# A change to a kernel

A Trainium2 kernel in Tile for eight cores. Each change is traced through the code before it is run; then its result is given, and at the end why.

## The inputs

From the reference program:

~~~python
kernel_name = 'mk_flamingo_gated_d2_seqx_r4_5016f5'
~~~

The reference program's inputs, by name, type and shape, before any split over the cores:

~~~text
x: bfloat16 [8, 256, 512]
ctx_2048: bfloat16 [8, 256, 512]
g_xattn: bfloat16 [2]
g_ffn: bfloat16 [2]
L0_xattn_Wh: bfloat16 [4, 128, 128]
L0_xattn_wg_w: bfloat16 [512, 512]
L0_xattn_wo_w: bfloat16 [512, 512]
L0_xattn_gn_gamma: bfloat16 [512]
L0_xattn_gn_beta: bfloat16 [512]
L0_ffn_W_up: bfloat16 [512, 512]
L0_ffn_W_down: bfloat16 [512, 512]
L0_ffn_W_gate: bfloat16 [8, 512]
L0_ffn_W_expert: bfloat16 [512, 512]
L1_ffn_w_gate: bfloat16 [512, 64]
L1_ffn_w_shared_up: bfloat16 [512, 256]
L1_ffn_w_shared_down: bfloat16 [128, 512]
L1_ffn_w_up: bfloat16 [64, 512, 128]
L1_ffn_w_down: bfloat16 [64, 64, 512]
~~~

## The kernel

This version passes the check below.

~~~python
from contextlib import ExitStack
import ml_dtypes
import numpy as np
import concourse.bass as bass
from concourse import mybir
BF = mybir.dt.bfloat16
HF = mybir.dt.float16
F32 = mybir.dt.float32
ALU = mybir.AluOpType
ACT = mybir.ActivationFunctionType
AX = mybir.AxisListType
NC8 = [list(range(8))]
D = 512
NE = 64
NPAIR = 33
GUARD_ENGINES = (mybir.EngineType.PE, mybir.EngineType.Activation, mybir.EngineType.DVE)
SC = float(1.0 / np.sqrt(32.0))
def input_shard_spec():
    return {"x": (None, ("core_a", "core_b", "hbm"), None)}
def _tables():
    S, H = 256, 4
    gam = 1.0 - 2.0 ** (-5.0 - np.arange(H, dtype=np.float64))
    idx = np.arange(S, dtype=np.float64)
    expo = idx[None, :] - idx[:, None]
    Dm = np.where(expo[None] <= 0, gam[:, None, None] ** expo[None], 0.0)
    Dn = Dm / np.sqrt(Dm.sum(-1))[:, None, :]
    Dn = Dn / np.sqrt(128.0)
    dn = np.zeros((8, 128, 256), np.float32)
    for c in range(8):
        dn[c] = Dn[:, 32 * c : 32 * c + 32, :].reshape(128, 256)
    pre = np.zeros((8, 4, 2, 8, 256), np.float32)
    b = np.arange(8)
    for c in range(8):
        for half in range(2):
            bp = 4 * half + np.arange(4)
            for R in range(8):
                m = (bp[:, None] < b[None, :]) | ((bp[:, None] == b[None, :]) & (R < c))
                pre[c, :, half, R, :] = np.repeat(m.astype(np.float32), 32, axis=1)
    p = np.arange(128)
    tri = ((p[:, None] < p[None, :]) & (p[:, None] // 32 == p[None, :] // 32)).astype(np.float32)
    bind = (p[:, None] // 32 == np.arange(4)[None, :]).astype(np.float32)
    return dn, pre, tri, bind
def kernel(tc, ins, outs):
    nc = tc.nc
    V, S, G, PE, SY = nc.vector, nc.scalar, nc.gpsimd, nc.tensor, nc.sync
    dn, pre, tri, bind = _tables()
    bf = ml_dtypes.bfloat16
    dn_d = nc.inline_tensor(dn, name="dn_tab")
    pre_d = nc.inline_tensor(pre.astype(bf), name="pre_tab")
    cst_d = nc.inline_tensor(np.concatenate([np.eye(128, dtype=np.float32), tri, bind], axis=1).astype(bf), name="cst_tab")
    idh_d = nc.inline_tensor(np.eye(128, dtype=np.float16), name="idh_tab")
    pid = nc.sync.partition_id()
    S.preload_act_table_set("exp_and_others")
    with ExitStack() as st:
        pool = st.enter_context(tc.sbuf_pool(name="sb", bufs=1))
        work = st.enter_context(tc.sbuf_pool(name="wk", bufs=2))
        ps = st.enter_context(tc.psum_pool(name="ps", bufs=2))
        psu = st.enter_context(tc.psum_pool(name="psu", bufs=4))
        acc = st.enter_context(tc.psum_pool(name="acc", bufs=1))
        dram = st.enter_context(tc.tile_pool(name="dr", bufs=1, space=bass.MemoryType.DRAM))
        stA = st.enter_context(ExitStack())
        pa_ = stA.enter_context(tc.sbuf_pool(name="sba", bufs=1))
        nbank = [0]
        def bank(dt=F32, n=512, name="bk"):
            nbank[0] += 1
            if nbank[0] % 3 == 0:
                return ps.tile([128, n], dt, name=name, tag="bk")
            return psu.tile([128, n], dt, name=name, tag="up")
        def small_bank(dt=F32, n=512, name="bk"):
            return ps.tile([128, n], dt, name=name, tag="bk")
        def big_bank(name):
            return psu.tile([128, 512], F32, name=name, tag="up")
        def evac2(out, in_, n):
            V.tensor_copy(out[:, 0 : n // 2], in_[:, 0 : n // 2])
            S.copy(out[:, n // 2 : n], in_[:, n // 2 : n])
        warm = pa_.tile([128, D], BF, name="warm")
        V.memset(warm[:], 0.0)
        def warm_up(n, src=None, out=None):
            lhsT = warm[:, 0:128] if src is None else ident
            src = warm[:] if src is None else src
            out = acc.tile([128, D], F32, name="pwarm", tag="y1")[:] if out is None else out
            for _ in range(n):
                PE.matmul(out=out, lhsT=lhsT, rhs=src, start=True, stop=True)
        cst = pool.tile([128, 260], BF, name="cst")
        idh = pool.tile([128, 128], HF, name="idh")
        xb = pa_.tile([128, 2, D], BF, name="xb")
        ctx = pa_.tile([128, 16, D], BF, name="ctx")
        wh = pa_.tile([128, 4, 128], BF, name="wh")
        wg = pa_.tile([128, 4, D], BF, name="wg")
        wo = pa_.tile([128, 4, D], BF, name="wo")
        wup = pa_.tile([128, 4, D], BF, name="wup")
        wdn = pa_.tile([128, 4, D], BF, name="wdn")
        wex = pa_.tile([128, 4, D], BF, name="wex")
        wgt = pa_.tile([8, D], BF, name="wgt")
        kz = pool.tile([128, 2, 4, D], BF, name="kz")
        cown = pool.tile([128, 2, D], BF, name="cown")
        dnm = pa_.tile([128, 256], F32, name="dnm")
        prem = pool.tile([4, 2, 8, 256], BF, name="prem")
        gam = pa_.tile([128, D], BF, name="gam")
        bet = pa_.tile([128, D], BF, name="bet")
        gates = pool.tile([128, 4], BF, name="gates")
        wgate1 = pool.tile([128, 4, NE], BF, name="wgate1")
        wsu = pool.tile([128, 4, 256], BF, name="wsu")
        wup1 = pool.tile([128, NE, 4, 128], BF, name="wup1")
        def ktile(w):
            return w[:, :].rearrange("(k p) d -> p k d", p=128)
        def bcast(v, n):
            return v[:].rearrange("(o n) -> o n", o=1).to_broadcast([128, n])
        SY.dma_start(out=xb[:], in_=ins["x"][:, :, :].rearrange("b j d -> (b j) d").rearrange("(t p) d -> p t d", p=128))
        SY.dma_start(out=idh[:], in_=idh_d[:, :])
        SY.dma_start(out=gates[:, 0:2], in_=bcast(ins["g_xattn"], 2))
        SY.dma_start(out=gates[:, 2:4], in_=bcast(ins["g_ffn"], 2))
        SY.dma_start(out=cst[:], in_=cst_d[:, :])
        SY.dma_start(out=wh[:], in_=ins["L0_xattn_Wh"][:, :, :].rearrange("h d e -> d h e"))
        cf = ins["ctx_2048"][:, :, :].rearrange("b s d -> (b s) d").rearrange("(q p) d -> p q d", p=128)
        for i in range(4):
            SY.dma_start(out=ctx[:, 4 * i : 4 * i + 4, :], in_=cf[:, 4 * i : 4 * i + 4, :])
        for T in range(2):
            SY.dma_start(out=cown[:, T, :], in_=ins["ctx_2048"][4 * T : 4 * T + 4, bass.ds(pid * 32, 32), :])
        SY.dma_start(out=dnm[:], in_=dn_d[bass.ds(pid, 1), :, :].rearrange("o p t -> (o p) t"))
        SY.dma_start(out=wg[:], in_=ktile(ins["L0_xattn_wg_w"]))
        SY.dma_start(out=gam[:], in_=bcast(ins["L0_xattn_gn_gamma"], D))
        SY.dma_start(out=bet[:], in_=bcast(ins["L0_xattn_gn_beta"], D))
        SY.dma_start(out=wo[:], in_=ktile(ins["L0_xattn_wo_w"]))
        SY.dma_start(out=wup[:], in_=ktile(ins["L0_ffn_W_up"]))
        SY.dma_start(out=wdn[:], in_=ktile(ins["L0_ffn_W_down"]))
        SY.dma_start(out=wex[:], in_=ktile(ins["L0_ffn_W_expert"]))
        SY.dma_start(out=wgt[:], in_=ins["L0_ffn_W_gate"][:, :])
        SY.dma_start(out=wgate1[:], in_=ins["L1_ffn_w_gate"][:, :].rearrange("(p k) e -> p k e", k=4))
        SY.dma_start(out=prem[:], in_=pre_d[bass.ds(pid, 1), :, :, :, :].rearrange("o b h r t -> (o b) h r t"))
        SY.dma_start(out=wsu[:], in_=ins["L1_ffn_w_shared_up"][:, :].rearrange("(p k) e -> p k e", k=4))
        upv = ins["L1_ffn_w_up"][:, :, :].rearrange("e (p k) h -> p e k h", k=4)
        for i in range(8):
            SY.dma_start(out=wup1[:, 8 * i : 8 * i + 8, :, :], in_=upv[:, 8 * i : 8 * i + 8, :, :])
        ident = cst[:, 0:128]
        trim = cst[:, 128:256]
        bindm = cst[:, 256:260]
        order = st.enter_context(ExitStack())
        order.enter_context(tc.manual_schedule(engines={mybir.EngineType.PE, mybir.EngineType.Activation, mybir.EngineType.DVE, mybir.EngineType.Pool}))
        nhalf = pool.tile([128, 2], F32, name="nhalf")
        G.memset(nhalf[:], -0.5)
        one4 = pool.tile([4, 1], BF, name="one4")
        G.memset(one4[:], 1.0)
        v1 = pool.tile([128, 4, 8, 33], BF, name="v1")
        G.memset(v1[:, :, :, 32:33], 1.0)
        warm_up(9)
        class Norm:
            def __init__(self, src, eps, name):
                self.src, self.eps = src, eps
                self.st6 = work.tile([128, 6], F32, name=name + "s")
                self.mv = work.tile([128, 2], F32, name=name + "m")
                self.rs = work.tile([128, 1], F32, name=name + "r")
            def stats(self):
                V.bn_stats(out=self.st6[:], in_=self.src)
            def rstd(self):
                V.bn_aggr(out=self.mv[:], in_=self.st6[:])
                V.tensor_scalar(out=self.rs[:], in0=self.mv[:, 1:2], scalar1=self.eps, scalar2=None, op0=ALU.add)
                G.tensor_tensor(out=self.rs[:], in0=self.rs[:], in1=nhalf[:, 0:1], op=ALU.pow)
            def apply(self, out):
                V.tensor_scalar(out=out, in0=self.src, scalar1=self.mv[:, 0:1], scalar2=self.rs[:], op0=ALU.subtract, op1=ALU.mult)
        def flip(src, bk, strided=False, name="ptt"):
            pt = bk(HF, 1024, name)
            for k in range(4):
                a = src[:, k::4] if strided else src[:, k * 128 : (k + 1) * 128]
                PE.transpose(out=pt[:, k * 128 : k * 128 + 128], in_=a, identity=idh[:])
            return pt
        def flat(t):
            return t.rearrange("p a b -> p (a b)")
        T2 = range(2)
        xT1 = pa_.tile([128, 2, 4, 128], HF, name="xT1")
        n1 = [Norm(xb[:, T, :], 1e-5, "l1") for T in T2]
        xn1 = [work.tile([128, D], HF, name="xn") for T in T2]
        for T in T2:
            n1[T].stats()
        for T in T2:
            n1[T].rstd()
        pw = bank(BF, 1024, "pw")
        whT = pa_.tile([128, 4, 128], BF, name="whT")
        for h in range(4):
            PE.transpose(out=pw[:, h * 128 : h * 128 + 128], in_=wh[:, h, :], identity=ident)
        S.copy(flat(whT[:]), pw[:, 0:512])
        for T in T2:
            n1[T].apply(xn1[T][:])
        pt = [flip(xn1[T], bank) for T in T2]
        pm = bank()
        mh = pa_.tile([128, 4, 128], BF, name="mh")
        for h in range(4):
            PE.matmul(out=pm[:, h * 128 : h * 128 + 128], lhsT=whT[:, h, :], rhs=whT[:, h, :], start=True, stop=True)
        evac2(flat(xT1[:, 0]), pt[0], 512)
        evac2(flat(mh[:]), pm, 512)
        evac2(flat(xT1[:, 1]), pt[1], 512)
        for T in T2:
            G.memset(kz[:, T], 0.0)
        for T in T2:
            for g4 in range(4):
                sl = slice(32 * g4, 32 * g4 + 32)
                G.tensor_copy(kz[sl, T, g4, :], cown[sl, T, :])
        ksq = [work.tile([128, D], BF, name="sq") for T in T2]
        for T in T2:
            G.tensor_tensor(out=ksq[T][:], in0=cown[:, T, :], in1=cown[:, T, :], op=ALU.mult)
        warm_up(4, flat(whT[:]))
        qT = pa_.tile([128, 4, 256], BF, name="qT")
        for T in T2:
            pq = bank()
            for h in range(4):
                PE.matmul(out=pq[:, h * 128 : h * 128 + 128], lhsT=mh[:, h, :], rhs=xT1[:, T, h, :], start=True, stop=True)
            V.tensor_copy(qT[:, 0:2, T * 128 : T * 128 + 128], pq[:, 0:256].rearrange("p (h t) -> p h t", h=2))
            S.copy(qT[:, 2:4, T * 128 : T * 128 + 128], pq[:, 256:512].rearrange("p (h t) -> p h t", h=2))
        ctxT = pa_.tile([128, 4, 8, 256], BF, name="ctxT")
        psc = acc.tile([128, 256], F32, name="psc", tag="y0")
        def scores(b):
            for h in range(4):
                PE.matmul(
                    out=psc[32 * h : 32 * h + 32, :], lhsT=qT[:, h, b * 32 : b * 32 + 32], rhs=ctxT[:, h, b, :],
                    start=b == 0, stop=b == 7, tile_position=(0, 32 * h),
                )
        for b in range(8):
            pt = bank(BF, 1024, "ptc")
            for h in range(4):
                for th in range(2):
                    PE.transpose(
                        out=pt[:, h * 256 + th * 128 : h * 256 + th * 128 + 128],
                        in_=ctx[:, 2 * b + th, h * 128 : h * 128 + 128], identity=ident,
                    )
            V.tensor_copy(ctxT[:, 0:2, b, :], pt[:, 0:512].rearrange("p (h t) -> p h t", h=2))
            S.copy(ctxT[:, 2:4, b, :], pt[:, 512:1024].rearrange("p (h t) -> p h t", h=2))
            if b < 3:
                warm_up(1, flat(xT1[:, 1]))
            if b > 1:
                scores(b - 2)
        scores(6)
        scores(7)
        am = pa_.tile([128, 256], F32, name="am")
        am1 = pa_.tile([128, 256], F32, name="am1")
        ab = pa_.tile([128, 256], BF, name="ab")
        V.tensor_tensor(out=am[:], in0=psc[:], in1=dnm[:], op=ALU.mult)
        V.tensor_scalar(out=am1[:], in0=am[:], scalar1=1.0, scalar2=None, op0=ALU.max)
        V.scalar_tensor_tensor(out=ab[:], in0=am[:], scalar=-1.0, in1=am1[:], op0=ALU.mult, op1=ALU.max)
        tg = pool.tile([128, 4], F32, name="tg")
        V.tensor_scalar(out=tg[:], in0=gates[:], scalar1=2.0, scalar2=80.0, op0=ALU.mult, op1=ALU.min)
        S.activation(out=tg[:], in_=tg[:], func=ACT.Exp)
        Wg_ = pa_.tile([128, 2, D], HF, name="Wg_")
        Wb_ = pa_.tile([128, 2, D], HF, name="Wb_")
        wr = [work.tile([128, D], HF, name="wr") for T in T2]
        def gate_matmul(T):
            pg = bank()
            for k in range(4):
                PE.matmul(out=pg[:], lhsT=xT1[:, T, k, :], rhs=wg[:, k, :], start=k == 0, stop=k == 3)
            S.activation(out=wr[T][:], in_=pg[:], func=ACT.Relu)
        def gate_fold(T):
            V.tensor_tensor(out=Wg_[:, T, :], in0=wr[T][:], in1=gam[:], op=ALU.mult)
            V.tensor_tensor(out=Wb_[:, T, :], in0=wr[T][:], in1=bet[:], op=ALU.mult)
        gate_matmul(0)
        pa = bank(BF, 1024, "pa")
        for th in range(2):
            PE.transpose(out=pa[:, th * 128 : th * 128 + 128], in_=ab[:, th * 128 : th * 128 + 128], identity=ident)
        aT = pa_.tile([128, 2, 128], BF, name="aT")
        V.tensor_copy(flat(aT[:]), pa[:, 0:256])
        V.tensor_scalar(out=tg[:], in0=tg[:], scalar1=1.0, scalar2=None, op0=ALU.add)
        V.reciprocal(out=tg[:], in_=tg[:])
        V.tensor_scalar(out=tg[:], in0=tg[:], scalar1=-2.0, scalar2=1.0, op0=ALU.mult, op1=ALU.add)
        gate_fold(0)
        oT = pa_.tile([128, 2, 4, 128], BF, name="oT")
        for T in T2:
            po = bank()
            for h in range(4):
                for b in range(4):
                    for th in range(2):
                        PE.matmul(
                            out=po[:, h * 128 + b * 32 : h * 128 + b * 32 + 32],
                            lhsT=ctx[:, 2 * (4 * T + b) + th, h * 128 : h * 128 + 128], rhs=aT[:, th, h * 32 : h * 32 + 32],
                            start=th == 0, stop=th == 1,
                        )
            evac2(oT[:, T].rearrange("p h t -> p (h t)"), po, 512)
        pOs = []
        for T in T2:
            pO = bank()
            pOs.append(pO)
            for h in range(4):
                PE.matmul(out=pO[:, h * 128 : h * 128 + 128], lhsT=oT[:, T, h, :], rhs=wh[:, h, :], start=True, stop=True)
        no = [Norm(pOs[T][:], 1e-3, "lo") for T in T2]
        nmrs = [work.tile([128, 1], F32, name="nmr") for T in T2]
        def shift(T):
            V.scalar_tensor_tensor(out=nmrs[T][:], in0=no[T].mv[:, 0:1], scalar=-1.0, in1=no[T].rs[:], op0=ALU.mult, op1=ALU.mult)
        no[0].stats()
        no[0].rstd()
        no[1].stats()
        shift(0)
        no[1].rstd()
        wupT = pa_.tile([128, 4, D], BF, name="wupT")
        wdnT = pa_.tile([128, 4, D], BF, name="wdnT")
        def flip_weight(src, dst, kk, eng):
            pt = bank(BF, 1024, "ptw")
            for k2 in range(2):
                for o in range(4):
                    PE.transpose(
                        out=pt[:, k2 * 512 + o * 128 : k2 * 512 + o * 128 + 128],
                        in_=src[:, o, (2 * kk + k2) * 128 : (2 * kk + k2) * 128 + 128], identity=ident,
                    )
            late.append((dst[:, 2 * kk : 2 * kk + 2, :], pt))
            if eng:
                evac_weight(eng)
        late = []
        def evac_weight(eng):
            dst, pt = late.pop()
            for k2 in range(2):
                (V.tensor_copy if eng[k2] == "V" else S.copy)(dst[:, k2, :], pt[:, k2 * 512 : k2 * 512 + 512])
        gate_matmul(1)
        flip_weight(wup, wupT, 0, "SS")
        gate_fold(1)
        shift(1)
        flip_weight(wup, wupT, 1, "")
        zs, wys = [], []
        for T in T2:
            z = work.tile([128, D], HF, name="z")
            S.activation(out=z[:], in_=pOs[T][:], func=ACT.Identity, scale=no[T].rs[:], bias=nmrs[T][:])
            zs.append(z)
            wys.append(work.tile([128, D], HF, name="xn"))
        evac_weight("SS")
        kmax = pool.tile([4, 2], F32, name="kmax")
        pns = []
        for T in T2:
            pns.append(bank())
            PE.matmul(out=pns[T][0:4, :], lhsT=bindm, rhs=ksq[T][:], start=True, stop=True)
        warm_up(5, oT[:, 1].rearrange("p h t -> p (h t)"))
        wyT = pa_.tile([128, 2, 4, 128], HF, name="wyT")
        x1 = pa_.tile([128, 2, D], F32, name="x1")
        V.tensor_tensor(out=zs[0][:], in0=zs[0][:], in1=Wg_[:, 0, :], op=ALU.mult)
        V.tensor_tensor(out=wys[0][:], in0=zs[0][:], in1=Wb_[:, 0, :], op=ALU.add)
        pt0 = flip(wys[0], bank)
        V.tensor_tensor(out=zs[1][:], in0=zs[1][:], in1=Wg_[:, 1, :], op=ALU.mult)
        evac2(wyT[:, 0].rearrange("p k t -> p (k t)"), pt0, 512)
        V.tensor_tensor(out=wys[1][:], in0=zs[1][:], in1=Wb_[:, 1, :], op=ALU.add)
        n2 = [Norm(x1[:, T, :], 1e-5, "l2") for T in T2]
        p_ = [bank(), None]
        def out_proj(T):
            for k in range(4):
                PE.matmul(out=p_[T][:], lhsT=wyT[:, T, k, :], rhs=wo[:, k, :], start=k == 0, stop=k == 3)
        def add_out(T):
            V.scalar_tensor_tensor(out=x1[:, T, :], in0=p_[T][:], scalar=tg[:, 0:1], in1=xb[:, T, :], op0=ALU.mult, op1=ALU.add)
        xn2 = [work.tile([128, D], HF, name="xn") for T in T2]
        out_proj(0)
        pt1 = flip(wys[1], bank)
        evac2(wyT[:, 1].rearrange("p k t -> p (k t)"), pt1, 512)
        p_[1] = bank()
        out_proj(1)
        for T in T2:
            V.reduce_max(out=kmax[:, T : T + 1], in_=pns[T][0:4, :], axis=AX.X)
        add_out(0)
        n2[0].stats()
        n2[0].rstd()
        add_out(1)
        n2[0].apply(xn2[0][:])
        n2[1].stats()
        n2[1].rstd()
        flip_weight(wdn, wdnT, 0, "SS")
        flip_weight(wdn, wdnT, 1, "SS")
        wgtT = pa_.tile([128, 4, 8], BF, name="wgtT")
        ptg = bank(BF, 1024, "ptg")
        for k in range(4):
            PE.transpose(out=ptg[:, k * 8 : k * 8 + 8], in_=wgt[:, k * 128 : k * 128 + 128], identity=ident[0:8, 0:8])
        S.copy(flat(wgtT[:]), ptg[:, 0:32])
        ptv = bank(BF, 1024, "ptv")
        for k in range(4):
            for T in T2:
                PE.transpose(out=ptv[:, k * 256 + T * 128 : k * 256 + T * 128 + 128], in_=cown[:, T, k * 128 : k * 128 + 128], identity=ident)
        for k in range(4):
            S.copy(v1[:, k, :, 0:32], ptv[:, k * 256 : k * 256 + 256].rearrange("p (g c) -> p g c", g=8))
        warm_up(3, wyT[:, 1].rearrange("p k t -> p (k t)"))
        xT2 = pa_.tile([128, 2, 4, 128], HF, name="xT2")
        uT = pa_.tile([128, 2, 4, 128], HF, name="uT")
        x2 = pool.tile([128, 2, D], F32, name="x2")
        qb = pool.tile([128, 2, D], HF, name="qb")
        pt = [flip(xn2[0], bank)]
        warm_up(2, xn2[0][:])
        evac2(xT2[:, 0].rearrange("p k t -> p (k t)"), pt[0], 512)
        n2[1].apply(xn2[1][:])
        class Ffn:
            def __init__(self, T):
                self.T = T
            def logits(self):
                self.pl = bank()
                for k in range(4):
                    PE.matmul(out=self.pl[:, 0:8], lhsT=xT2[:, self.T, k, :], rhs=wgtT[:, k, :], start=k == 0, stop=k == 3)
            def top2(self):
                t8 = work.tile([128, 8], F32, name="t8")
                V.max(out=t8[:], in_=self.pl[:, 0:8])
                self.e2 = work.tile([128, 1], F32, name="e2")
                V.tensor_tensor(out=self.e2[:], in0=t8[:, 1:2], in1=t8[:, 0:1], op=ALU.subtract)
                S.activation(out=self.e2[:], in_=self.e2[:], func=ACT.Exp)
            def top2_sum(self):
                r1 = work.tile([128, 1], F32, name="r1")
                V.tensor_scalar(out=r1[:], in0=self.e2[:], scalar1=1.0, scalar2=None, op0=ALU.add)
                V.reciprocal(out=r1[:], in_=r1[:])
                self.rw = work.tile([128, 1], F32, name="rw")
                V.scalar_tensor_tensor(out=self.rw[:], in0=self.e2[:], scalar=r1[:], in1=r1[:], op0=ALU.mult, op1=ALU.add)
                V.tensor_tensor(out=self.rw[:], in0=self.rw[:], in1=tg[:, 2:3], op=ALU.mult)
            def up(self):
                self.pu = bank()
                for o in range(4):
                    for k in range(4):
                        PE.matmul(out=self.pu[:, o * 128 : o * 128 + 128], lhsT=wupT[:, k, o * 128 : o * 128 + 128], rhs=xT2[:, self.T, k, :], start=k == 0, stop=k == 3)
            def relu(self):
                ud = uT[:, self.T].rearrange("p k t -> p (k t)")
                V.tensor_scalar(out=ud[:, 0:256], in0=self.pu[:, 0:256], scalar1=0.0, scalar2=None, op0=ALU.max)
                S.activation(out=ud[:, 256:512], in_=self.pu[:, 256:512], func=ACT.Relu)
            def expert(self):
                self.pe = bank()
                for k in range(4):
                    PE.matmul(out=self.pe[:], lhsT=xT2[:, self.T, k, :], rhs=wex[:, k, :], start=k == 0, stop=k == 3)
            def add_expert(self):
                xs = x1[:, self.T, :]
                V.scalar_tensor_tensor(out=xs, in0=self.pe[:], scalar=self.rw[:], in1=xs, op0=ALU.mult, op1=ALU.add)
            def down(self, bk):
                self.pd = bk()
                for k in range(4):
                    PE.matmul(out=self.pd[:], lhsT=uT[:, self.T, k, :], rhs=wdnT[:, k, :], start=k == 0, stop=k == 3)
            def add_down(self):
                V.scalar_tensor_tensor(out=x2[:, self.T, :], in0=self.pd[:], scalar=tg[:, 2:3], in1=x1[:, self.T, :], op0=ALU.mult, op1=ALU.add)
                self.n3 = Norm(x2[:, self.T, :], 1e-5, "l3")
                self.n3.stats()
                self.n3.rstd()
        f0, f1 = Ffn(0), Ffn(1)
        flags = pool.tile([1, 1], mybir.dt.int32, name="flags")
        class Bound:
            def __init__(self, T):
                self.T = T
            def square(self):
                self.sq = work.tile([128, D], BF, name="sq")
                V.tensor_tensor(out=self.sq[:], in0=qb[:, self.T, :], in1=qb[:, self.T, :], op=ALU.mult)
            def norms(self):
                self.pn = small_bank()
                PE.matmul(out=self.pn[0:4, :], lhsT=bindm, rhs=self.sq[:], start=True, stop=True)
            def product(self):
                qm = work.tile([4, 1], F32, name="qm")
                V.reduce_max(out=qm[:], in_=self.pn[0:4, :], axis=AX.X)
                self.pr = work.tile([4, 1], BF, name="prd")
                V.tensor_tensor(out=self.pr[:], in0=qm[:], in1=kmax[:, self.T : self.T + 1], op=ALU.mult)
        def flag(bounds):
            pf = small_bank()
            for n_, b in enumerate(bounds):
                PE.matmul(out=pf[0:1, 0:1], lhsT=b.pr[:], rhs=one4[:], start=n_ == 0, stop=n_ == len(bounds) - 1)
            V.tensor_scalar(out=flags[:], in0=pf[0:1, 0:1], scalar1=4900.0 * 32.0, scalar2=None, op0=ALU.is_gt)
        pks, prs = {}, {}
        def qk(i):
            T, g4, nt = i // 16, i // 4 % 4, i % 4
            pks[i] = big_bank("pk")
            PE.matmul(out=pks[i][:], lhsT=kz[:, T, g4, nt * 128 : nt * 128 + 128], rhs=qb[:, T, :], start=True, stop=True)
        b0, b1 = Bound(0), Bound(1)
        f0.logits()
        f0.up()
        f0.top2()
        f0.expert()
        f0.relu()
        pt.append(flip(xn2[1], bank))
        f0.down(bank)
        f0.top2_sum()
        f0.add_expert()
        evac2(xT2[:, 1].rearrange("p k t -> p (k t)"), pt[1], 512)
        f1.logits()
        f1.up()
        f0.add_down()
        f1.top2()
        f1.relu()
        f1.expert()
        f0.n3.apply(qb[:, 0, :])
        for i in range(4):
            qk(i)
        f1.down(small_bank)
        f1.top2_sum()
        f1.add_expert()
        f1.add_down()
        b0.square()
        stA.close()
        pb_ = st.enter_context(tc.sbuf_pool(name="sbb", bufs=1, reuse_waits="tile"))
        pTs = [pb_.tile([128, 4, D], BF, name="pT%d" % i) for i in T2]
        rT = pb_.tile([128, 2, 2, 4, 128], HF, name="rT")
        x3 = x2
        xT4 = pb_.tile([128, 2, 4, 128], HF, name="xT4")
        every = [pb_.tile([4, 8, NE], BF, name="every%d" % T) for T in T2]
        wdn1 = pb_.tile([128, NPAIR, D], BF, name="wdn1")
        gt = [pb_.tile([128, 32, 128], BF, name="gt%d" % T) for T in T2]
        hT = [pb_.tile([128, NPAIR, 128], BF, name="hT%d" % T) for T in T2]
        SY.dma_start(out=wdn1[:, 32, :], in_=ins["L1_ffn_w_shared_down"][:, :])
        dnv = ins["L1_ffn_w_down"][:, :, :].rearrange("(j e2) h d -> (e2 h) j d", e2=2)
        for i in range(4):
            SY.dma_start(out=wdn1[:, 8 * i : 8 * i + 8, :], in_=dnv[:, 8 * i : 8 * i + 8, :])
        def normalise(T, pr):
            for i in range(2):
                prv = pr[i][:, 0:264].rearrange("p (m c) -> p m c", c=33)
                rc = work.tile([128, 8], F32, name="rc")
                V.reciprocal(out=rc[:], in_=prv[:, :, 32])
                V.tensor_tensor(
                    out=rT[:, 0, T, 2 * i : 2 * i + 2, :].rearrange("p m (g c) -> p (m g) c", c=32), in0=prv[:, :, 0:32],
                    in1=rc[:].rearrange("p (m o) -> p m o", o=1).to_broadcast([128, 8, 32]), op=ALU.mult,
                )
        def pr_banks():
            return [acc.tile([128, 512], F32, name="pr%d" % i, tag="y%d" % i) for i in T2]
        def weighted(T, g4, pT, pr):
            for mt in range(4):
                o = (mt % 2) * 132 + g4 * 33
                for nt in range(4):
                    PE.matmul(out=pr[mt // 2][:, o : o + 33], lhsT=pT[:, nt, mt * 128 : mt * 128 + 128], rhs=v1[:, nt, 4 * T + g4, :], start=nt == 0, stop=nt == 3)
        def attend_true_max(q):
            T, g4 = q // 4, q % 4
            pq, pr = small_bank(), small_bank()
            pT, nmb = hT[0][:, 0:16, :].rearrange("p (n a) b -> p n (a b)", n=4), gt[1]
            kzq = kz[:].rearrange("p t g n -> p (t g) n")
            v1q = v1[:]
            mx = work.tile([128, 1], F32, name="mx", bufs=1)
            rc = work.tile([128, 4], F32, name="rcs", bufs=1)
            qs = qb[:, bass.ds(T, 1), :].rearrange("p o m -> p (o m)")
            ks = kzq[:, bass.ds(q, 1), :].rearrange("p o n -> p (o n)")
            for mt in range(4):
                PE.matmul(out=pq[:], lhsT=qb[:, bass.ds(T, 1), mt * 128 : mt * 128 + 128].rearrange("p o m -> p (o m)"), rhs=ks, start=True, stop=True)
                V.reduce_max(out=mx[:], in_=pq[:], axis=AX.X)
                V.tensor_scalar(out=mx[:], in0=mx[:], scalar1=-1.0, scalar2=None, op0=ALU.mult)
                V.tensor_copy(nmb[:, mt, :], mx[:].to_broadcast([128, 128]))
            for nt in range(4):
                PE.matmul(out=pq[:], lhsT=kzq[:, bass.ds(q, 1), nt * 128 : nt * 128 + 128].rearrange("p o n -> p (o n)"), rhs=qs, start=True, stop=False)
                for mt in range(4):
                    PE.matmul(out=pq[:, mt * 128 : mt * 128 + 128], lhsT=nmb[:, mt, :], rhs=ident, start=False, stop=mt == 3)
                S.activation(out=pT[:, nt, :], in_=pq[:], func=ACT.Exp, scale=SC)
            for mt in range(4):
                for nt in range(4):
                    PE.matmul(out=pr[:, mt * 33 : mt * 33 + 33], lhsT=pT[:, nt, mt * 128 : mt * 128 + 128], rhs=v1q[:, nt, bass.ds(q, 1), :].rearrange("p o c -> p (o c)"), start=nt == 0, stop=nt == 3)
            prv = pr[:, 0:132].rearrange("p (m c) -> p m c", c=33)
            V.reciprocal(out=rc[:], in_=prv[:, :, 32])
            V.tensor_tensor(
                out=rT[:, 1, bass.ds(T, 1), :, bass.ds(g4 * 32, 32)].rearrange("p o m c -> p (o m) c"), in0=prv[:, :, 0:32],
                in1=rc[:].rearrange("p (m o) -> p m o", o=1).to_broadcast([128, 4, 32]), op=ALU.mult,
            )
        def guard():
            rv = nc.values_load(flags[0:1, 0:1], engines=mybir.ALL_ENGINES, min_val=0, max_val=1)
            with tc.If(rv > 0):
                with tc.For_i(0, 8) as q:
                    attend_true_max(q)
            return rv
        def exp(i):
            S.activation(out=pTs[i // 4 % 2][:, i % 4, :], in_=pks.pop(i)[:], func=ACT.Exp, scale=SC)
        def pv(q):
            T, g4 = q // 4, q % 4
            if g4 == 0:
                prs[T] = pr_banks()
            weighted(T, g4, pTs[q % 2], prs[T])
        class Tail:
            def __init__(self, T):
                self.T = T
            def residual(self):
                T = self.T
                pt = small_bank(HF, 1024, "ptr")
                for mt in range(4):
                    PE.transpose(out=pt[:, mt * 128 : mt * 128 + 128], in_=rT[:, bass.ds(self.slot, 1), T, mt, :].rearrange("p o m -> p (o m)"), identity=idh[:])
                V.scalar_tensor_tensor(out=x3[:, T, :], in0=pt[:, 0:512], scalar=tg[:, 1:2], in1=x2[:, T, :], op0=ALU.mult, op1=ALU.add)
                n4 = Norm(x3[:, T, :], 1e-5, "l4")
                n4.stats()
                n4.rstd()
                self.xn4 = work.tile([128, D], HF, name="xn")
                n4.apply(self.xn4[:])
            def flip(self):
                pt = flip(self.xn4, small_bank, strided=True)
                V.tensor_copy(xT4[:, self.T].rearrange("p k t -> p (k t)"), pt[:, 0:512])
        class Routing:
            def __init__(self, T):
                self.T = T
            def select(self):
                pl = small_bank()
                for k in range(4):
                    PE.matmul(out=pl[:, 0:NE], lhsT=xT4[:, self.T, k, :], rhs=wgate1[:, k, :], start=k == 0, stop=k == 3)
                self.lgt = work.tile([128, NE], F32, name="lgt")
                V.tensor_copy(self.lgt[:], pl[:, 0:NE])
                m8 = work.tile([128, 8], F32, name="m8")
                self.sel = work.tile([128, NE], BF, name="sel")
                V.max(out=m8[:], in_=self.lgt[:])
                V.tensor_scalar(out=self.sel[:], in0=self.lgt[:], scalar1=m8[:, 5:6], scalar2=None, op0=ALU.is_ge)
            def counts(self):
                T = self.T
                pc = small_bank()
                PE.matmul(out=pc[0:4, 0:NE], lhsT=bindm, rhs=self.sel[:], start=True, stop=True)
                cnt = work.tile([4, NE], BF, name="cnt")
                V.tensor_copy(cnt[:], pc[0:4, 0:NE])
                with tc.collective(replica_groups=NC8, shared_outs=[every[T][:]], sems=1) as cc:
                    (recv,) = cc.sems
                    cc.remote_dma_broadcast_einops(every[T][:], cnt[:], remote_sem=recv, repeat="R p f -> S p R f")
                    cc.wait_inc(recv, 16, acquire=[every[T][:]])
            def weights(self, tanh_):
                self.sg = sg = work.tile([128, NE], F32, name="sg")
                if tanh_:
                    S.activation(out=sg[:], in_=self.lgt[:], func=ACT.Tanh, scale=0.5)
                    V.scalar_tensor_tensor(out=sg[:], in0=sg[:], scalar=1.0, in1=self.sel[:], op0=ALU.add, op1=ALU.mult)
                else:
                    S.activation(out=sg[:], in_=self.lgt[:], func=ACT.Exp, scale=-1.0)
                    V.tensor_scalar(out=sg[:], in0=sg[:], scalar1=1.0, scalar2=None, op0=ALU.add)
                    V.reciprocal(out=sg[:], in_=sg[:])
                    V.tensor_tensor(out=sg[:], in0=sg[:], in1=self.sel[:], op=ALU.mult)
                sw = work.tile([128, 1], F32, name="sw")
                V.reduce_sum(out=sw[:], in_=sg[:], axis=AX.X)
                V.reciprocal(out=sw[:], in_=sw[:])
                V.tensor_scalar(out=sg[:], in0=sg[:], scalar1=sw[:], scalar2=None, op0=ALU.mult)
            def places(self):
                T = self.T
                pp = small_bank()
                PE.matmul(out=pp[:, 0:NE], lhsT=trim, rhs=self.sel[:], start=True, stop=False)
                for half in range(T + 1):
                    for R in range(8):
                        PE.matmul(
                            out=pp[:, 0:NE], lhsT=prem[:, half, R, T * 128 : T * 128 + 128], rhs=every[half][:, R, :],
                            start=False, stop=half == T and R == 7,
                        )
                self.wt = work.tile([128, NE], BF, name="wt")
                V.scalar_tensor_tensor(out=self.wt[:], in0=pp[:, 0:NE], scalar=256.0, in1=self.sg[:], op0=ALU.is_lt, op1=ALU.mult)
            def spread(self):
                T = self.T
                pt = small_bank(BF, 1024, "ptw2")
                PE.transpose(out=pt[0:NE, 0:128], in_=self.wt[:], identity=ident)
                wT = work.tile([NE, 128], BF, name="wT")
                V.tensor_copy(wT[:], pt[0:NE, 0:128])
                wTd = dram.tile([NE, 128], BF, name="wTd%d" % T)
                SY.dma_start(out=wTd[:], in_=wT[:])
                wTv = wTd[:].rearrange("(j e2) t -> e2 j t", e2=2)
                for q in range(2):
                    for e2_ in range(2):
                        SY.dma_start(
                            out=gt[T][64 * e2_ : 64 * e2_ + 64, 16 * q : 16 * q + 16, :],
                            in_=wTv[e2_ : e2_ + 1, 16 * q : 16 * q + 16, :].to_broadcast([64, 16, 128]),
                        )
        pend = []
        def flush(n):
            while len(pend) > n:
                hs, g_, v_, lo, w_ = pend.pop(0)
                sgt = work.tile([128, 512], BF, name="sgt")
                S.activation(out=sgt[lo, 0:w_], in_=g_, func=ACT.Silu)
                V.tensor_tensor(out=hs, in0=sgt[lo, 0:w_], in1=v_, op=ALU.mult)
        def up_shared(T):
            pu = big_bank("pu")
            for half in range(2):
                for k in range(4):
                    PE.matmul(out=pu[:, half * 128 : half * 128 + 128], lhsT=wsu[:, k, 128 * half : 128 * half + 128], rhs=xT4[:, T, k, :], start=k == 0, stop=k == 3)
            pend.append((hT[T][:, 32, :], pu[:, 128:256], pu[:, 0:128], slice(0, 128), 128))
        def up_half(T, jj, par):
            lo = slice(64 * par, 64 * par + 64)
            pu = big_bank("pu")
            for a in range(4):
                e = 2 * (4 * jj + a) + par
                for k in range(4):
                    PE.matmul(out=pu[:, a * 128 : a * 128 + 128], lhsT=wup1[:, e, k, :], rhs=xT4[:, T, k, :], start=k == 0, stop=k == 3)
            pend.append((flat(hT[T][lo, 4 * jj : 4 * jj + 4, :]), pu[0:64, :], pu[64:128, :], lo, 512))
        def up_block(T, jj):
            for par in range(2):
                up_half(T, jj, par)
                flush(0)
        def gate_block(T, jj):
            hs = flat(hT[T][:, 4 * jj : 4 * jj + 4, :])
            G.tensor_tensor(out=hs, in0=hs, in1=flat(gt[T][:, 4 * jj : 4 * jj + 4, :]), op=ALU.mult)
        ov = outs[0][:, :, :].rearrange("(t b) (r j) d -> t b j r d", t=2, r=8)
        def moe_down(T, cuts):
            for n_cut, (c0, c1) in enumerate(cuts):
                py = acc.tile([128, D], F32, name="py", tag="y%d" % ((T + n_cut) % 2))
                for n_, j in enumerate([32] + list(range(32))):
                    PE.matmul(out=py[:, c0:c1], lhsT=hT[T][:, j, :], rhs=wdn1[:, j, c0:c1], start=n_ == 0, stop=n_ == 32)
                w_ = c1 - c0
                yo = pb_.tile([128, w_], BF, name="yo%d_%d" % (T, c0))
                fin = pb_.tile([128, 8, w_], BF, name="fin%d_%d" % (T, c0))
                V.scalar_tensor_tensor(out=yo[:], in0=py[:, c0:c1], scalar=tg[:, 3:4], in1=x3[:, T, c0:c1], op0=ALU.mult, op1=ALU.add)
                with tc.collective(replica_groups=NC8, shared_outs=[fin[:]], sems=1) as cc:
                    (recv,) = cc.sems
                    cc.remote_dma_broadcast_einops(fin[:], yo[:], remote_sem=recv, repeat="R p f -> S p R f")
                    cc.wait_inc(recv, 16, acquire=[fin[:]])
                for b in range(4):
                    (S if T and b % 2 else SY).dma_start(out=ov[T, b, :, :, c0:c1], in_=fin[32 * b : 32 * b + 32, :, :])
        t0, t1, r0, r1 = Tail(0), Tail(1), Routing(0), Routing(1)
        def step(i):
            exp(i)
            if i + 4 < 32:
                qk(i + 4)
            if i % 4 == 0 and i:
                pv(i // 4 - 1)
        step(0)
        step(1)
        f1.n3.apply(qb[:, 1, :])
        b1.square()
        step(2)
        b0.norms()
        b0.product()
        step(3)
        step(4)
        step(5)
        b1.norms()
        b1.product()
        step(6)
        step(7)
        step(8)
        flag([b0, b1])
        step(9)
        step(10)
        t0.slot = t1.slot = guard()
        for i in range(11, 17):
            step(i)
        normalise(0, prs[0])
        step(17)
        step(18)
        t0.residual()
        for i in range(19, 27):
            step(i)
        t0.flip()
        step(27)
        step(28)
        r0.select()
        step(29)
        r0.weights(False)
        step(30)
        step(31)
        up_half(0, 0, 0)
        pv(7)
        normalise(1, prs[1])
        r0.counts()
        up_half(0, 0, 1)
        flush(1)
        t1.residual()
        up_half(0, 1, 0)
        flush(1)
        up_half(0, 1, 1)
        flush(1)
        up_half(0, 2, 0)
        flush(1)
        r0.places()
        up_half(0, 2, 1)
        flush(1)
        t1.flip()
        r0.spread()
        up_half(0, 3, 0)
        flush(1)
        r1.select()
        up_half(0, 3, 1)
        flush(1)
        r1.counts()
        up_shared(0)
        flush(0)
        r1.weights(True)
        for jj in range(4, 7):
            up_block(0, jj)
        for jj in range(4):
            gate_block(0, jj)
        r1.places()
        up_block(0, 7)
        r1.spread()
        up_shared(1)
        flush(0)
        for jj in range(4, 8):
            gate_block(0, jj)
        for jj in range(4):
            up_block(1, jj)
        for jj in range(4):
            gate_block(1, jj)
        moe_down(0, [(0, D)])
        for jj in range(4, 8):
            up_block(1, jj)
            gate_block(1, jj)
        moe_down(1, [(0, 256), (256, 384), (384, 512)])
~~~

## The check

Each version is built for the chip and then run in the instruction-level simulator with its race detector on. The run must end, and the outputs must be finite and agree with the reference within bounds. A version can fail by a data race, a semaphore race, a deadlock, NaN or inf, wrong values, a read of memory that it has not written, or a refusal by the build. The simulator fills memory that was never written with NaN and refuses most reads of bytes that still belong to an earlier tile. Tile gives a tile its slot at its first write; tiles of one tag take their slots in the order in which the code first writes them, while other ready work may be reordered; a deadlock over slots is found when the kernel is built. The race detector takes semaphore waits and drains, with what follows from them, as order. Queue order serves between TensorE's matmuls and transposes, except in the row-tile case below; on another engine it does not order a compute instruction's write after an earlier compute instruction's read, whatever the distance. It also counts as data races, when nothing orders them, two engines on one PSUM bank and 32-partition quadrant, reads included; two matmuls from different row tiles of one tiling mode into one bank and quadrant; and two Pool instructions in which different Q7 cores both read or both write the same 16 partitions, the cores being counted from each operand's start partition. A wait on an engine's compute instruction covers its earlier compute instructions. Most reads of SBUF or PSUM bytes last written under another tensor's name are refused, padding included.

## Change 1, to the kernel above

~~~diff
--- before.py
+++ after.py
@@ -70,9 +70,6 @@
             return ps.tile([128, n], dt, name=name, tag="bk")
         def big_bank(name):
             return psu.tile([128, 512], F32, name=name, tag="up")
-        def evac2(out, in_, n):
-            V.tensor_copy(out[:, 0 : n // 2], in_[:, 0 : n // 2])
-            S.copy(out[:, n // 2 : n], in_[:, n // 2 : n])
         warm = pa_.tile([128, D], BF, name="warm")
         V.memset(warm[:], 0.0)
         def warm_up(n, src=None, out=None):
@@ -186,16 +183,16 @@
         mh = pa_.tile([128, 4, 128], BF, name="mh")
         for h in range(4):
             PE.matmul(out=pm[:, h * 128 : h * 128 + 128], lhsT=whT[:, h, :], rhs=whT[:, h, :], start=True, stop=True)
-        evac2(flat(xT1[:, 0]), pt[0], 512)
-        evac2(flat(mh[:]), pm, 512)
-        evac2(flat(xT1[:, 1]), pt[1], 512)
+        V.tensor_copy(flat(xT1[:, 0]), pt[0][:, 0:512])
+        S.copy(flat(mh[:]), pm[:])
+        V.tensor_copy(flat(xT1[:, 1]), pt[1][:, 0:512])
         for T in T2:
             G.memset(kz[:, T], 0.0)
         for T in T2:
             for g4 in range(4):
                 sl = slice(32 * g4, 32 * g4 + 32)
                 G.tensor_copy(kz[sl, T, g4, :], cown[sl, T, :])
-        ksq = [work.tile([128, D], BF, name="sq") for T in T2]
+        ksq = [work.tile([128, D], BF, name="ksq") for T in T2]
         for T in T2:
             G.tensor_tensor(out=ksq[T][:], in0=cown[:, T, :], in1=cown[:, T, :], op=ALU.mult)
         warm_up(4, flat(whT[:]))
@@ -204,8 +201,7 @@
             pq = bank()
             for h in range(4):
                 PE.matmul(out=pq[:, h * 128 : h * 128 + 128], lhsT=mh[:, h, :], rhs=xT1[:, T, h, :], start=True, stop=True)
-            V.tensor_copy(qT[:, 0:2, T * 128 : T * 128 + 128], pq[:, 0:256].rearrange("p (h t) -> p h t", h=2))
-            S.copy(qT[:, 2:4, T * 128 : T * 128 + 128], pq[:, 256:512].rearrange("p (h t) -> p h t", h=2))
+            (V.tensor_copy if T else S.copy)(qT[:, :, T * 128 : T * 128 + 128], pq[:].rearrange("p (h t) -> p h t", h=4))
         ctxT = pa_.tile([128, 4, 8, 256], BF, name="ctxT")
         psc = acc.tile([128, 256], F32, name="psc", tag="y0")
         def scores(b):
@@ -222,8 +218,7 @@
                         out=pt[:, h * 256 + th * 128 : h * 256 + th * 128 + 128],
                         in_=ctx[:, 2 * b + th, h * 128 : h * 128 + 128], identity=ident,
                     )
-            V.tensor_copy(ctxT[:, 0:2, b, :], pt[:, 0:512].rearrange("p (h t) -> p h t", h=2))
-            S.copy(ctxT[:, 2:4, b, :], pt[:, 512:1024].rearrange("p (h t) -> p h t", h=2))
+            (S.copy if b in (1, 3, 5) else V.tensor_copy)(ctxT[:, :, b, :], pt[:].rearrange("p (h t) -> p h t", h=4))
             if b < 3:
                 warm_up(1, flat(xT1[:, 1]))
             if b > 1:
@@ -271,7 +266,7 @@
                             lhsT=ctx[:, 2 * (4 * T + b) + th, h * 128 : h * 128 + 128], rhs=aT[:, th, h * 32 : h * 32 + 32],
                             start=th == 0, stop=th == 1,
                         )
-            evac2(oT[:, T].rearrange("p h t -> p (h t)"), po, 512)
+            (V.tensor_copy if T else S.copy)(oT[:, T].rearrange("p h t -> p (h t)"), po[:])
         pOs = []
         for T in T2:
             pO = bank()
@@ -279,13 +274,14 @@
             for h in range(4):
                 PE.matmul(out=pO[:, h * 128 : h * 128 + 128], lhsT=oT[:, T, h, :], rhs=wh[:, h, :], start=True, stop=True)
         no = [Norm(pOs[T][:], 1e-3, "lo") for T in T2]
-        nmrs = [work.tile([128, 1], F32, name="nmr") for T in T2]
-        def shift(T):
-            V.scalar_tensor_tensor(out=nmrs[T][:], in0=no[T].mv[:, 0:1], scalar=-1.0, in1=no[T].rs[:], op0=ALU.mult, op1=ALU.mult)
+        nmr = work.tile([128, 1], F32, name="nmr")
+        zs = [work.tile([128, D], HF, name="z") for T in T2]
+        wys = [work.tile([128, D], HF, name="xn") for T in T2]
         no[0].stats()
         no[0].rstd()
+        V.scalar_tensor_tensor(out=zs[0][:], in0=pOs[0][:], scalar=no[0].mv[:, 0:1], in1=Wg_[:, 0, :], op0=ALU.subtract, op1=ALU.mult)
+        V.scalar_tensor_tensor(out=wys[0][:], in0=zs[0][:], scalar=no[0].rs[:], in1=Wb_[:, 0, :], op0=ALU.mult, op1=ALU.add)
         no[1].stats()
-        shift(0)
         no[1].rstd()
         wupT = pa_.tile([128, 4, D], BF, name="wupT")
         wdnT = pa_.tile([128, 4, D], BF, name="wdnT")
@@ -307,29 +303,14 @@
                 (V.tensor_copy if eng[k2] == "V" else S.copy)(dst[:, k2, :], pt[:, k2 * 512 : k2 * 512 + 512])
         gate_matmul(1)
         flip_weight(wup, wupT, 0, "SS")
-        gate_fold(1)
-        shift(1)
-        flip_weight(wup, wupT, 1, "")
-        zs, wys = [], []
-        for T in T2:
-            z = work.tile([128, D], HF, name="z")
-            S.activation(out=z[:], in_=pOs[T][:], func=ACT.Identity, scale=no[T].rs[:], bias=nmrs[T][:])
-            zs.append(z)
-            wys.append(work.tile([128, D], HF, name="xn"))
-        evac_weight("SS")
-        kmax = pool.tile([4, 2], F32, name="kmax")
-        pns = []
-        for T in T2:
-            pns.append(bank())
-            PE.matmul(out=pns[T][0:4, :], lhsT=bindm, rhs=ksq[T][:], start=True, stop=True)
-        warm_up(5, oT[:, 1].rearrange("p h t -> p (h t)"))
         wyT = pa_.tile([128, 2, 4, 128], HF, name="wyT")
         x1 = pa_.tile([128, 2, D], F32, name="x1")
-        V.tensor_tensor(out=zs[0][:], in0=zs[0][:], in1=Wg_[:, 0, :], op=ALU.mult)
-        V.tensor_tensor(out=wys[0][:], in0=zs[0][:], in1=Wb_[:, 0, :], op=ALU.add)
         pt0 = flip(wys[0], bank)
+        gate_fold(1)
+        V.tensor_copy(wyT[:, 0].rearrange("p k t -> p (k t)"), pt0[:, 0:512])
+        V.scalar_tensor_tensor(out=nmr[:], in0=no[1].mv[:, 0:1], scalar=-1.0, in1=no[1].rs[:], op0=ALU.mult, op1=ALU.mult)
+        S.activation(out=zs[1][:], in_=pOs[1][:], func=ACT.Identity, scale=no[1].rs[:], bias=nmr[:])
         V.tensor_tensor(out=zs[1][:], in0=zs[1][:], in1=Wg_[:, 1, :], op=ALU.mult)
-        evac2(wyT[:, 0].rearrange("p k t -> p (k t)"), pt0, 512)
         V.tensor_tensor(out=wys[1][:], in0=zs[1][:], in1=Wb_[:, 1, :], op=ALU.add)
         n2 = [Norm(x1[:, T, :], 1e-5, "l2") for T in T2]
         p_ = [bank(), None]
@@ -340,12 +321,11 @@
             V.scalar_tensor_tensor(out=x1[:, T, :], in0=p_[T][:], scalar=tg[:, 0:1], in1=xb[:, T, :], op0=ALU.mult, op1=ALU.add)
         xn2 = [work.tile([128, D], HF, name="xn") for T in T2]
         out_proj(0)
+        flip_weight(wup, wupT, 1, "SS")
         pt1 = flip(wys[1], bank)
-        evac2(wyT[:, 1].rearrange("p k t -> p (k t)"), pt1, 512)
+        V.tensor_copy(wyT[:, 1].rearrange("p k t -> p (k t)"), pt1[:, 0:512])
         p_[1] = bank()
         out_proj(1)
-        for T in T2:
-            V.reduce_max(out=kmax[:, T : T + 1], in_=pns[T][0:4, :], axis=AX.X)
         add_out(0)
         n2[0].stats()
         n2[0].rstd()
@@ -373,7 +353,7 @@
         qb = pool.tile([128, 2, D], HF, name="qb")
         pt = [flip(xn2[0], bank)]
         warm_up(2, xn2[0][:])
-        evac2(xT2[:, 0].rearrange("p k t -> p (k t)"), pt[0], 512)
+        V.tensor_copy(xT2[:, 0].rearrange("p k t -> p (k t)"), pt[0][:, 0:512])
         n2[1].apply(xn2[1][:])
         class Ffn:
             def __init__(self, T):
@@ -401,9 +381,7 @@
                     for k in range(4):
                         PE.matmul(out=self.pu[:, o * 128 : o * 128 + 128], lhsT=wupT[:, k, o * 128 : o * 128 + 128], rhs=xT2[:, self.T, k, :], start=k == 0, stop=k == 3)
             def relu(self):
-                ud = uT[:, self.T].rearrange("p k t -> p (k t)")
-                V.tensor_scalar(out=ud[:, 0:256], in0=self.pu[:, 0:256], scalar1=0.0, scalar2=None, op0=ALU.max)
-                S.activation(out=ud[:, 256:512], in_=self.pu[:, 256:512], func=ACT.Relu)
+                S.activation(out=uT[:, self.T].rearrange("p k t -> p (k t)"), in_=self.pu[:], func=ACT.Relu)
             def expert(self):
                 self.pe = bank()
                 for k in range(4):
@@ -422,6 +400,11 @@
                 self.n3.rstd()
         f0, f1 = Ffn(0), Ffn(1)
         flags = pool.tile([1, 1], mybir.dt.int32, name="flags")
+        kmax = pool.tile([4, 2], F32, name="kmax")
+        def key_bound(T):
+            pn = small_bank()
+            PE.matmul(out=pn[0:4, :], lhsT=bindm, rhs=ksq[T][:], start=True, stop=True)
+            V.reduce_max(out=kmax[:, T : T + 1], in_=pn[0:4, :], axis=AX.X)
         class Bound:
             def __init__(self, T):
                 self.T = T
@@ -456,7 +439,7 @@
         f0.down(bank)
         f0.top2_sum()
         f0.add_expert()
-        evac2(xT2[:, 1].rearrange("p k t -> p (k t)"), pt[1], 512)
+        V.tensor_copy(xT2[:, 1].rearrange("p k t -> p (k t)"), pt[1][:, 0:512])
         f1.logits()
         f1.up()
         f0.add_down()
@@ -660,7 +643,7 @@
                     PE.matmul(out=py[:, c0:c1], lhsT=hT[T][:, j, :], rhs=wdn1[:, j, c0:c1], start=n_ == 0, stop=n_ == 32)
                 w_ = c1 - c0
                 yo = pb_.tile([128, w_], BF, name="yo%d_%d" % (T, c0))
-                fin = pb_.tile([128, 8, w_], BF, name="fin%d_%d" % (T, c0))
+                fin = pb_.tile([128, 8, w_], BF, name="fin%d_%d" % (T, c0)) if T else gt[0][:].rearrange("p (r a) b -> p r (a b)", r=8)
                 V.scalar_tensor_tensor(out=yo[:], in0=py[:, c0:c1], scalar=tg[:, 3:4], in1=x3[:, T, c0:c1], op0=ALU.mult, op1=ALU.add)
                 with tc.collective(replica_groups=NC8, shared_outs=[fin[:]], sems=1) as cc:
                     (recv,) = cc.sems
@@ -677,21 +660,21 @@
                 pv(i // 4 - 1)
         step(0)
         step(1)
+        key_bound(0)
         f1.n3.apply(qb[:, 1, :])
         b1.square()
-        step(2)
+        for i in range(2, 6):
+            step(i)
+        key_bound(1)
+        step(6)
         b0.norms()
         b0.product()
-        step(3)
-        step(4)
-        step(5)
+        step(7)
         b1.norms()
         b1.product()
-        step(6)
-        step(7)
         step(8)
+        step(9)
         flag([b0, b1])
-        step(9)
         step(10)
         t0.slot = t1.slot = guard()
         for i in range(11, 17):
~~~

### Trace

1. The diff, hunk by hunk.
- `evac2` is removed.
- xT1, mh: each bank is read by one engine. `ksq` gets its own tag in `wk`.
- qT, ctxT, oT: each whole-bank copy goes to one engine, ACT or DVE.
- Output norm: `nmrs`/`shift` become one `nmr`. T=0 goes through two DVE `scalar_tensor_tensor`; T=1 keeps ACT Identity. `zs` and `wys` are made earlier.
- `flip_weight(wup, wupT, 1, ...)` moves after `out_proj(0)`. The `pns` banks, their maxima and `warm_up(5, ...)` go, so the `bank()` count shifts.
- wyT, xT2, uT: single-engine evacuation.
- `key_bound(T)` uses a `bk` bank and writes `kmax`; it is called among the steps.
- `fin` for T=0 becomes a view of `gt[0]`.
- Norms, products and flag are re-placed among the steps.

2. Is every `evac2` use gone? Replacements exist for xT1 (twice), mh, oT, wyT (twice) and xT2 (twice). Shapes: `pq[:]` as (4,128) matches `qT[:, :, T*128:...]`; BF `pt` of 1024 as (4,256) matches `ctxT[:, :, b, :]`; HF sources are cut to 0:512. ACT and DVE may both read PSUM, and every destination is SBUF. No stale name remains.

3. PSUM slots, with PE, ACT, DVE and Pool each kept in code order. Every third `bank()` call is `bk`. Counting: pw 1, flips 2 and 3, pm 4, pq 5 and 6, ptc 7 to 14, pg 15, pa 16, po 17 and 18, pO 19 and 20, pg 21, ptw 22, pt0 23, p_[0] 24, ptw 25, pt1 26, p_[1] 27, wdn flips 28 and 29, ptg 30, ptv 31, flip 32, f0.pl 33, pu 34, pe 35, flip 36, pd 37, f1.pl 38, pu 39, pe 40.

4. Tag `up`, four slots: 1, 2, 4, 5, 7, 8, 10, 11, 13, 14, 16, 17, 19, 20, 22, 23, 25, 26, 28, 29, 31, 32, 34, 35, 37, 38, 40, then qk 0 to 3.
- First reuse: 7 waits for pw, already copied to whT.
- Middle: 25 comes after the read of 19, `pOs[0]`, by the `zs[0]` line above; 26 comes after the read of 20, `pOs[1]`, by the Identity above.
- Last: 40 waits for 34 (f0.relu), qk0 for 35 (f0.add_expert), qk1 for 37 (f0.add_down), qk2 for 38 (f1.top2).
- qk3 waits for 40, whose reader `f1.add_expert()` stands after qk3 in the code. Is that a cycle?

5. `f1.add_expert` on DVE needs `pe`, which PE wrote before qk0, and `rw`, which follows from `e2` on ACT. Ahead of it on DVE stand `f0.n3.apply` and `top2_sum`. None needs qk3 or `f1.down`; `add_down`, which needs `f1.down`, comes later. PE therefore stalls at qk3 until DVE gets there, and no loop closes. The cost is only time.

6. Tag `bk`, two slots: 3, 6, 9, 12, 15, 18, 21, 24, 27, 30, 33, 36, 39, f1.down, then key_bound(0), key_bound(1), b0.norms, b1.norms, flag. p_[0] waits for 18 (oT copy), p_[1] for 21 (Relu), ptg for `add_out(0)`, f0.pl for `add_out(1)`. f1.down waits for the xT2 copy of 36. key_bound(0) waits for f1.relu, key_bound(1) for f1.add_down, b0.norms for the first `reduce_max`. Each reader is earlier in the code.

7. DVE, ACT and PE around the norm. DVE: `no[0]`, zs[0], wys[0], `no[1]`, gate_fold(1), wyT copy, nmr, then after ACT's Identity the zs[1] multiply. PE: gate_matmul(1), wup flip 0, pt0, out_proj(0), wup flip 1, pt1. pt0 needs wys[0], gate_fold(1) needs Relu of pg 21, and Identity needs nmr. Each points backwards. `late` is assigned before the first `flip_weight` call, and "SS" empties it.

8. Is the T=0 algebra right? `zs[0]` is (pO − mean)·Wg, and `wys[0]` is zs·rs + Wb, the same as ((pO − mean)·rs)·Wg + Wb. `Wg_[:, 0]` comes from `gate_fold(0)` earlier. Each instruction has at most one PSUM tensor input.

9. Range: zs[0] is fp16 and now holds an unnormalised product. The weights `ab` are max(|am|, 1), and dnm can reach about gam^-255/√128, some 290 on the last core's first head. If Wh preserves variance, pO could reach tens of thousands, and the product could pass 65504 and become inf. With weights of order 0.02 it would be a few thousand at most. The lines of `setup_float32` are left out, so this stays a risk without a finding. Relative rounding in fp16 is otherwise unchanged in kind.

10. Work tags. `xn`: wys[0] takes the slot of xn1[0], whose flips came long before; xn2[0] takes wys[0]'s after pt0, and xn2[1] takes wys[1]'s after pt1. `z`: two tiles, two slots. `ksq` lives in `wk`, outside `stA`, so `key_bound` after `stA.close()` still reads it.

11. `kmax` columns: key_bound(0) precedes `b0.product` and key_bound(1) precedes `b1.product`. Both columns are written under that name before being read, and `flag` follows both products. b1.square precedes b1.norms.

12. Space: `ksq` adds 2 KiB to `wk`. The late pool loses fin0, 8 KiB. The early pool is about 93 KiB, against roughly 99 KiB for the late pool before the change, so the new peak is below the old one.

13. `fin` over `gt[0]`: [128, 32, 128] BF becomes [128, 8, 512], contiguous per r, and `fin[:]` and `fin[32*b:...]` index the view. Who still reads gt[0]? Only `gate_block(0, 0..7)` on Pool, all coded before `moe_down(0)`. Could a peer's broadcast land while this core is still gating? `shared_outs=[fin[:]]` declares the destination, and a collective's ready signals are what peers wait for; the access belongs to tile gt[0], so the earlier Pool reads are tracked dependencies. `attend_true_max` uses gt[1] only. The output DMAs read after `cc.wait_inc(recv, 16, acquire=[fin[:]])`, and the bytes keep the name gt0.

14. Bank conflicts: giving one engine each evacuation that was split removes ACT and DVE sharing a bank there. `key_bound`'s matmul and `reduce_max` are ordered by data.

15. Weighing: no certain fault appears. The riskiest new access is the peers' writes into gt[0], closed by `shared_outs=[fin[:]]` with the tracked reads of `gate_block`. The fp16 range of zs[0] remains the main doubt. The forecast is that the version should pass.

Verdict before the run: it passes the check (chance of passing: 77 in 100).

### Result

The version produced NaN or inf.

~~~text
concourse.bass_interp.WorkerFailure: Worker process crashed during simulation: 6 (exit code 1), 7 (exit code 1), 8 (exit code 1)
Worker 6 raised bass_rust.NonfiniteError: z_502 has 1 nonfinite elements, 0.00152587890625%
(The other workers' errors are in this exception's `raised`, and on stderr.)
~~~

## Trying a fix

Step 9 found it: z_502 is likely zs[0], unnormalised in fp16; zs[1] is normalised first. 0.00152587890625% is one of its 128 × 512 elements. Storing zs[0] in float32 keeps the two-instruction form; the rs multiply bounds it before fp16 wys[0].

~~~diff
--- before.py
+++ after.py
@@ -276,5 +276,5 @@
         no = [Norm(pOs[T][:], 1e-3, "lo") for T in T2]
         nmr = work.tile([128, 1], F32, name="nmr")
-        zs = [work.tile([128, D], HF, name="z") for T in T2]
+        zs = [work.tile([128, D], HF if T else F32, name="z") for T in T2]
         wys = [work.tile([128, D], HF, name="xn") for T in T2]
         no[0].stats()
~~~

Float32 holds the product beyond 65504, and wys[0] is rounded only after rs has normalised it. Both z slots grow to 2 KiB, adding 2 KiB to wk; the late pool's lost 8 KiB leaves room, since the early pool of about 93 KiB now sets the peak. Order and slots stay the same. The remaining doubt is a fault hidden behind the overflow, chiefly the peers' writes into gt[0]. Chance of passing: 85 in 100.

The patched version passed the check.

The pass confirms that the float32 store of `zs[0]` removes the nonfinite element and that the check finds no other fault; the patched version was not run on a chip. The patch cures the fault and keeps the two DVE instructions. It gives up 2 KiB of `wk`, because both `z` slots grow. The view of `gt[0]`, which the forecast doubted, passed as well.

## Why change 1 failed

The rule is fp16 range arithmetic on the code's lines: a finite `HF` value reaches at most 65504. The old kernel applied `scale=no[T].rs[:]` in the ACT Identity before any fp16 store. A normalised row of 512 lies within about √511, or 23, so that store was safe in fp16; `zs[1]` still goes that way.

A chip would likely be harmed too (not run): `wys[0]` takes the element into `out_proj` and so into x1.

The trace in hindsight. Step 9 reached the right store and the right factor, about 290, and wrote that "the product could pass 65504 and become inf". It then let the matter go as "a risk without a finding", since the lines of `setup_float32` are left out, and set beside it that weights of order 0.02 would give "a few thousand at most". That weight scale was picked without support.

The scale of the inputs is indeed not printed, so the overflow could not be proved from these lines. The printed code still showed the direction. The previous version bounded z by `rs` before its 16-bit store; the new line removes that bound while `zs` stays `HF`, and the decay table's largest entries grow with the core number. That outweighed the concern that step 15 named as riskiest, the peers' writes into `gt[0]`, with which the patched version passed.

Step 8 proved the two formulas equal in exact arithmetic only; it did not ask for the size of the intermediate. Step 10 checked the slots of `z` and not its dtype. The counts of banks in steps 3 to 6 hold up on a recount.

To carry over. When a change moves a normalising factor past a store, bound the unnormalised intermediate against the largest value of the tile's dtype, using the growing constant tables on the worst core. If the old order had a bound and the new one has none, weigh that as a likely fault.
